# A change to a kernel

A Trainium2 kernel in Tile. Each change is traced through the code before it is run; then its result is given, and at the end why.

## The inputs

From the reference program:

~~~python
kernel_name = 'mk_hybrid_d1_jaxref_r8_64bb93'
~~~

The reference program's inputs, by name, type and shape:

~~~text
L0_attn_a_x: float32 [8, 512, 128]
L0_attn_a_Wq: float32 [128, 128]
L0_attn_a_Wk: float32 [128, 128]
L0_attn_a_Wv: float32 [128, 128]
L0_attn_a_Wb: float32 [16, 128]
L0_attn_a_Wo: float32 [128, 128]
L0_attn_a_conv_q: float32 [128, 4]
L0_attn_a_conv_k: float32 [128, 4]
L0_attn_a_conv_v: float32 [128, 4]
L0_attn_a_o_norm_w: float32 [8]
L0_attn_b_Wq: float32 [128, 128]
L0_attn_b_Wk: float32 [128, 128]
L0_attn_b_Wv: float32 [128, 128]
L0_attn_b_Wo: float32 [128, 128]
L0_attn_b_bo: float32 [128]
L0_ffn_Wg: float32 [128, 8]
L0_ffn_W1: float32 [8, 128, 256]
L0_ffn_W2: float32 [8, 256, 128]
~~~

## The kernel

This version passes the check below. Parts that the changes do not touch are left out, as marked.

~~~python
import math
import re
from contextlib import ExitStack
import concourse.bass as bass
import concourse.tile as tile
from concourse import mybir
from concourse.masks import make_identity
from concourse._compat import with_exitstack
F32 = mybir.dt.float32
BF16 = mybir.dt.bfloat16
I32 = mybir.dt.int32
AF = mybir.ActivationFunctionType
ALU = mybir.AluOpType
AX = mybir.AxisListType
PSUM = bass.MemoryType.PSUM
DRAM = bass.MemoryType.DRAM
P = 128
NH = 16
HD = 8
NB = 8
CH = 64
HB = 4
NE = 8
NF = 256
V1 = HD + 1
TK = 4
SUB = 4
LANES = 4
LEAD = 4
ROWS = 8
AHEAD_BY = 3
GENERAL = 5
SETS = 3
BUSY = 0.7
TAPS_ON = ("DVE", "DVE", "DVE")
TURNED = 1
QUERIES_ON_POOL = ()
ELU_ON_POOL = ()
CORRECTED_ON_POOL = tuple(range(8))
TAPS_ON_PE = 4
SUMS_ON_POOL = ()
PREPARED_ON_POOL = ()
VALUES_ON_POOL = ()
ADDED_ON_PE = ()
AHEAD_OF = 0
PLANS = 4
LANDS = 3.4
PASSES = (
# ... lines 49 to 51 left out
FAVOURED = {
    ("b", 1): -9, ("b", 2): -10, ("b", 4): 13, ("b", 5): -9, ("b", 6): 201, ("b", 7): -13, ("b", 7.5): 9,
    ("beside",): -2, ("f", 3): -4, ("f", 4): 27, ("f", 5): 4, ("f", 6): -3, ("f", 7): 34, ("f", 7.5): -5,
    ("g", 0): 9, ("g", 2): 13, ("g", 3): 32, ("g", 4): -4, ("g", 7): 2, ("outputs",): 17, ("prepare", 2): 3,
    ("prepare", 4): 6, ("prepare", 6): -1, ("recur", 3): -80, ("recur", 5): -11, ("recur", 7): -90,
}
HALVED = (7,)
LN_EPS = 1e-5
ATT_A_EPS = 1e-6
ATT_B_EPS = 1e-5
TABLES = ("exp", "silu", "sqrt")
TABLE_OF = {AF.Exp: "exp", AF.Tanh: "exp", AF.Silu: "silu", AF.Sqrt: "sqrt"}
def snapped(us):
    return math.floor(us * 1e6 + 0.5) / 1e6
class Event:
    at = None
    causes = ()
class Stream:
    def __init__(self, state, key, part, steps):
        self.state, self.key, self.part, self.steps = state, key, part, steps
        self.on = None
        self.done = self.spawned = 0
class Weaver:
    def __init__(self, chains, favoured, ahead=0.0):
        self.chains, self.favoured, self.ahead = chains, favoured, ahead
        self.clock = {}
        self.table = None
        self.stream = Stream(None, (), None, None)
        self.now, self.on, self.lag = 0.0, None, 0.0
        self.since, self.causes = 0.0, []
        self.live = []
        self.steps = []
        self.waiting = None
    def took(self, engine, us, lag=0.1, table=None, lands=0.0):
        start = max(self.clock.get(engine, 0.0), self.now if engine == self.on else self.seen())
        if table and table != self.table:
            self.table = table
            start += 1.3
        start = snapped(start)
        self.clock[engine] = start + us
        step = self.stream.key, self.stream.done
        self.steps.append((engine, us, table, self.waited(engine), step, start))
        self.stream.done += 1
        self.now, self.on, self.lag = start + us + lands, engine, lag
        self.since, self.causes = self.now, [(len(self.steps) - 1, lands, lag, engine)]
    def waited(self, engine=None):
        moved = self.now - self.since
        return [(i, us + moved + (0.0 if on == engine else lag)) for i, us, lag, on in self.causes]
    def seen(self):
        return self.now + self.lag
    def goes_on(self, at):
        if at > self.seen():
            self.now, self.on, self.lag = at, None, 0.0
# ... lines 105 to 112 left out
        for i, us, lag, on in self.causes + [(i, us, 0.0, None) for i, us in causes]:
# ... lines 114 to 117 left out
    def state(self):
        return self.now, self.on, self.lag, self.since, self.causes
    def spawn(self, steps, part=None):
        ended = Event()
        def run():
            yield from steps
            ended.at, ended.causes = self.seen(), self.waited()
        of = self.stream
        self.live.append(Stream(self.state(), (of.key, of.spawned), part or of.part, run()))
        of.spawned += 1
        return ended
    def run(self):
        def start(s):
            at, was_on, lag = s.state[:3]
            if isinstance(s.on, Event):
                return max(at + lag, s.on.at)
            engine = "ACT" if s.on in TABLES else s.on
            at = max(at + (lag if was_on != engine else 0.0), self.clock.get(engine, 0.0))
            return at + (1.3 if s.on in TABLES and s.on != self.table else 0.0)
        def order(s):
            behind = self.chains.get((s.key, s.done), 0.0) + self.favoured.get(s.part, 0)
            return -behind, starts[s]
        while self.live:
# ... lines 141 to 144 left out
            one = min((s for s in able if starts[s] <= soon), key=order)
            if one.on == "PE" and self.waiting:
                self.waiting(starts[one] - self.clock.get("PE", 0.0))
            self.stream = one
# ... lines 149 to 158 left out
    def behind(self):
        length = [step[1] for step in self.steps]
        for n in range(len(length) - 1, -1, -1):
            for i, us in self.steps[n][3]:
                length[i] = max(length[i], self.steps[i][1] + us + length[n])
        return {step[4]: us for step, us in zip(self.steps, length)}
# ... lines 165 to 170 left out
        free = dict.fromkeys(self.clock, end)
# ... lines 172 to 185 left out
class Slots:
    def __init__(self, weaver, pool, shape, key, n, held=None):
        self.weaver, self.pool, self.shape, self.key, self.held = weaver, pool, shape, key, held
        self.free = [(0.0, i) for i in range(n)]
        self.freed = Event()
        self.causes = {i: () for i in range(n)}
        self.taken = {}
    def take(self, name):
        while not self.free:
            yield self.freed
        at, i = min(self.free)
        self.free.remove((at, i))
        self.weaver.joins(at, self.causes[i])
        if self.held:
            t = self.held[i]
        else:
            t = self.pool.tile(self.shape, F32, tag=f"{self.key}{i}", name=f"{self.key}_{name}")
        self.taken[id(t)] = t, i
        return t
    def give(self, t):
        _, i = self.taken.pop(id(t))
        self.free.append((self.weaver.seen(), i))
        self.causes[i] = self.freed.causes = self.weaver.waited()
        self.freed.at = self.weaver.seen()
        self.freed = Event()
class Shape:
    def __init__(self, shape):
        self.shape = tuple(shape)
    def __getitem__(self, index):
        index = index if isinstance(index, tuple) else (index,)
        kept = [
            len(range(*i.indices(n))) if isinstance(i, slice) else 1
            for i, n in zip(index, self.shape) if not isinstance(i, int)
        ]
        return Shape(kept + list(self.shape[len(index) :]))
    def rearrange(self, pattern, **sizes):
        old, new = (
            [part.strip("()").split() for part in re.findall(r"\(.*?\)|\w+", side)]
            for side in pattern.split("->")
        )
        for parts, n in zip(old, self.shape):
            known = math.prod(sizes[p] for p in parts if p in sizes)
            sizes.update({p: n // known for p in parts if p not in sizes})
        return Shape(math.prod(sizes[p] for p in parts) for parts in new)
    def unsqueeze(self, at):
        return Shape(self.shape[:at] + (1,) + self.shape[at:])
    def to_broadcast(self, shape):
        return Shape(shape)
class Quiet:
    def tile(self, shape, *args, **kw):
        return Shape(shape)
    def value_load(self, *args, **kw):
        return 0
    def __getattr__(self, name):
        return self
    def __call__(self, *args, **kw):
        return self
    def __enter__(self):
        return self
    def __exit__(self, *args):
        pass
class Timed:
    def __init__(self, weaver, engine, key):
        self.weaver, self.engine, self.key = weaver, engine, key
    def __getattr__(self, op):
        call = getattr(self.engine, op)
        def issue(*args, **kw):
            r = call(*args, **kw)
            self.weaver.took(*duration(self.key, op, args, kw))
            return r
        return issue
def free_size(ap):
    n = 1
    for d in ap.shape[1:]:
        n *= d
    return n
# ... lines 262 to 296 left out
        for _ in range(n):
# ... lines 298 to 318 left out
):
    nc = tc.nc
    B, T, D = x.shape
    NCH = T // CH
    ND = NH * HD
    const = ctx.enter_context(tc.tile_pool(name="const", bufs=1))
    dram = ctx.enter_context(tc.tile_pool(name="dram", bufs=2, space=DRAM))
    xp = ctx.enter_context(tc.tile_pool(name="xp", bufs=LEAD + 2))
    work = ctx.enter_context(tc.tile_pool(name="work", bufs=1))
    small = ctx.enter_context(tc.tile_pool(name="small", bufs=1))
    pair = ctx.enter_context(tc.tile_pool(name="pair", bufs=2))
    slots = ctx.enter_context(tc.tile_pool(name="slots", bufs=1))
    ps = ctx.enter_context(tc.tile_pool(name="ps", bufs=1, space=PSUM))
    factors = ps.tile([P, 2, 2, SUB, TK, HD], F32, name="factors")
    spawn = weaver.spawn
    pe = Timed(weaver, nc.tensor, "PE")
# ... lines 335 to 339 left out
    ones = const.tile([P, P], BF16, name="ones")
    nc.vector.memset(ones, 1.0)
    wa = const.tile([P, 3 * D + NH], F32, name="wa")
    nc.sync.dma_start(wa, a_wT)
    cw = const.tile([P, 3, 4], F32, name="cw")
    nc.scalar.dma_start(cw, a_conv)
    woa = const.tile([P, D], F32, name="woa")
    nc.scalar.dma_start(woa, a_woT)
    onw = const.tile([P, 1], F32, name="onw")
    nc.scalar.dma_start(onw, a_onorm)
    wg = const.tile([P, NE + 1], F32, name="wg")
    nc.scalar.dma_start(wg[:, 0:NE], f_wg)
    nc.vector.memset(wg[:, NE:], -(float(D) ** -1.5))
    resident = [const.tile([P, 2 * NF], F32, name=f"resident_{e}") for e in range(NE)]
    wb = const.tile([P, 3 * D], F32, name="wb")
    wob = const.tile([P, D], F32, name="wob")
    bob = const.tile([P, D], F32, name="bob")
    ident = const.tile([P, P], F32, name="ident")
    make_identity(nc, ident)
    centre = const.tile([P, P], F32, name="centre")
    nc.vector.tensor_scalar(centre, ident, 1.0 / D, None, ALU.subtract)
    squares = const.tile([P, D], BF16, name="squares")
    nc.vector.tensor_scalar(woa, woa, onw, None, ALU.mult)
    tri = const.tile([P, P], F32, name="tri")
# ... lines 364 to 368 left out
    hmask = const.tile([P, ND + NH], F32, name="hmask")
# ... lines 370 to 380 left out
    rank = const.tile([P, HB, NE], F32, name="rank")
    for e in range(NE):
        nc.vector.memset(rank[:, :, e : e + 1], float(NE - e))
    mhalf = const.tile([P, HB], F32, name="mhalf")
    nc.gpsimd.memset(mhalf, -0.5)
    wc = [resident[NE - 3 + s].rearrange("p (k d) -> p k d", k=4) for s in range(3)]
    late = const.tile([P, NB, 3], F32, name="late")
    nc.gpsimd.memset(late, 0.0)
    halo = const.tile([P, 3, NB, 3], F32, name="halo")
    nc.gpsimd.memset(halo, 0.0)
    sbd = const.tile([P, NB, ND + NH], F32, name="sbd")
    v1s = [const.tile([P, ND + NH], F32, name=f"v1_{i}") for i in range(3)]
    for i in range(3):
        nc.gpsimd.memset(v1s[i][:, ND:], 1.0)
    def held_in(n, shape, key, pool_=slots):
        return Slots(weaver, pool_, shape, key, n)
    banks = held_in(GENERAL, [P, 512], "s", ps)
    long_banks = held_in(7 - GENERAL, [P, 512], "y", ps)
    ys = held_in(4, [P, NB, CH], "y")
    cvs = held_in(2, [P, NB, CH + 3], "cv")
# ... lines 401 to 452 left out
    def centred(w, n, name):
        pt = yield from banks.take(f"cw_{name}")
        yield "PE"
        pe.matmul(pt[:, 0:n], centre, w, start=True, stop=True)
        yield "ACT"
        act.copy(w, pt[:, 0:n])
        banks.give(pt)
    xts = {}
    done = {}
    def fired(*key):
        return done.setdefault(key, Event())
    def fire(*key):
        fired(*key).at, fired(*key).causes = weaver.seen(), weaver.waited()
    def all_of(events):
        for e in events:
            yield e
    def layer_norm(xt, name, tag):
        mean = small.tile([P, HB], F32, tag="mean" + tag, name=f"mean_{name}")
# ... lines 471 to 476 left out
        ss = small.tile([P, HB], F32, tag="ss" + tag, name=f"ss_{name}")
# ... lines 478 to 483 left out
        rs = small.tile([P, 2, HB], F32, tag="rs" + tag, name=f"rs_{name}")
# ... lines 485 to 490 left out
        xn = work.tile([P, HB, D], F32, tag="xn" + tag, name=f"xn_{name}")
# ... lines 492 to 498 left out
    def inverse_deviation(xt, mean, name, tag):
        nb = xt.shape[1]
        ss = small.tile([P, HB], F32, tag="ss" + tag, name=f"ss_{name}")[:, 0:nb]
        for j in range(nb):
            yield "ACT"
            act.activation(
                squares, xt[:, j, :], AF.Square, bias=mean[:, j : j + 1], scale=float(D) ** -0.5,
                accum_out=ss[:, j : j + 1],
            )
        rs = small.tile([P, HB], F32, tag="rs" + tag, name=f"rs_{name}")[:, 0:nb]
        yield "POOL"
        pool.tensor_scalar(rs, ss, LN_EPS, None, ALU.add)
        pool.tensor_tensor(rs, rs, mhalf[:, 0:nb], ALU.pow)
        weaver.took("POOL", 0.8)
        return rs
    def transposed(src, dst, name, n=None):
        n = n or src.shape[1]
        pt = yield from banks.take(f"pt_{name}")
        yield "PE"
        for j in range(n):
            pe.transpose(pt[:, j * P : (j + 1) * P], src[:, j, :], ident)
        yield "ACT"
        act.copy(dst[:, 0 : n * P], pt[:, 0 : n * P])
        banks.give(pt)
    def in_units(dram, c, i):
        return dram[:, c * CH : (c + 1) * CH, :].rearrange("(j i) t d -> i t j d", i=2)[i]
    NS = CH // TK
    ready = {}
    def prepare(c):
        n = f"a{c}"
        scr = dram.tile([3, NB, NH * HD, CH], F32, tag="scr", name=f"scr_{c}")
        scb = dram.tile([NB, NH, CH], F32, tag="scb", name=f"scb_{c}")
        scn = dram.tile([3, NB, NH, CH], F32, tag="scn", name=f"scn_{c}")
        xt = xp.tile([P, HB, D], F32, tag="x", name=f"x_{n}")
# ... lines 533 to 537 left out
        xnT = work.tile([P, NB, CH + 3], F32, tag="xnTa", name=f"xnT_{n}")
# ... lines 539 to 550 left out
        y_of, of = {}, {}
        def taken():
            if c >= AHEAD_BY:
                yield fired("delta", c - AHEAD_BY)
            if c > 0:
                yield fired("backed", c - 1)
            of["qk"] = pair.tile([P, 2, HD, CH], F32, tag="qk", name=f"qk_{c}", bufs=1)
            of["vv"] = pair.tile([P, HD, CH], F32, tag="vv", name=f"vv_{c}", bufs=1)
            of["be"] = pair.tile([P, CH], F32, tag="be", name=f"be_{c}", bufs=1)
            of["kq"] = pair.tile([P, 2, CH, HD], F32, tag="kq", name=f"kq_{c}", bufs=AHEAD_BY)
            of["sq"] = [
                pair.tile([P, CH, HD], F32, tag=f"t8{s}", name=f"sq_{c}_{s}", bufs=1) for s in range(2)
            ]
            of["nrm"] = pair.tile([P, 2, CH], F32, tag="nrm", name=f"nrm_{c}", bufs=AHEAD_BY)
            of["qks"] = pair.tile([P, TK, NS], F32, tag="qk0", name=f"qk0_{c}", bufs=AHEAD_BY)
            fire("room", c)
        room = spawn(taken())
        def over_heads(src, to, i):
            pb = yield from banks.take(f"pn_{n}_{i}")
            bt = yield from ys.take(f"nt_{n}_{i}")
            yield "PE"
            pe.matmul(pb[:NH, :], hmask[:, ND:], src, start=True, stop=True)
            fire("over heads", c, i)
            yield "ACT"
            act.copy(bt[:NH], pb[:NH, :].rearrange("p (b t) -> p b t", b=NB))
            banks.give(pb)
            yield "SP"
            sp.dma_start(scn[i].rearrange("b h t -> h b t"), bt[:NH])
            ys.give(bt)
            yield "SP"
            sp.dma_start(to, scn[i].rearrange("b h t -> (b h) t"))
        def norms_of(s, y):
            yield fired("room", c)
            flat = of["sq"][s].rearrange("p t d -> p (t d)")
            yield "ACT"
            act.activation(flat, y.rearrange("p b t -> p (b t)"), AF.Square)
            fire("squared", c, s)
            nrm = of["nrm"]
            yield from over_heads(flat, nrm[:, s], s)
            yield "DVE"
            dve.tensor_scalar(nrm[:, s], nrm[:, s], ATT_A_EPS * ATT_A_EPS, None, ALU.max)
            fire("norms", c, s)
        def q_by_k():
# ... lines 594 to 596 left out
            pq = pair.tile([P, CH, HD], F32, tag="t80", name=f"pq_{c}", bufs=1)
# ... lines 598 to 600 left out
            for to, i, j in ((0, 0, 0), (1, 1, 1), (2, 1, 0), (3, 2, 3)):
                yield "POOL"
                pool.tensor_tensor(by_step[:, :, to], yq[:, :, :, i], yk[:, :, :, j], ALU.mult)
            ys.give(y_of[0])
            ys.give(y_of[1])
            fire("y free", c)
            yield from over_heads(flat, of["qks"].rearrange("p i s -> p (i s)"), 2)
        def beta():
            pb = yield from banks.take(f"pb_{n}")
            if c > 0:
                yield fired("y free", c - 1)
            bt = yield from ys.take(f"bt_{n}")
            yield "PE"
            pe.matmul(pb[:NH, :], wa[:, 3 * D :], xnT[:, :, 3:], start=True, stop=True)
            fire("projected", c, 3)
            yield "exp"
            act.activation(
                bt[:NH], pb[:NH, :].rearrange("p (b t) -> p b t", b=NB), AF.Tanh, scale=0.5
            )
            banks.give(pb)
            yield "SP"
            sp.dma_start(scb.rearrange("b h t -> h b t"), bt[:NH])
            ys.give(bt)
            yield fired("room", c)
            yield "SP"
            sp.dma_start(of["be"], scb.rearrange("b h t -> (b h) t"))
        def convolved(s):
            if c < TAPS_ON_PE:
                yield tapped[0]
                pp = yield from banks.take(f"pp_{n}_{s}")
                for k in range(4):
                    yield "PE"
                    pe.matmul(
                        pp, wc[s][:, k, :], xnT[:, :, k : k + CH], start=(k == 0), stop=(k == 3)
                    )
                fire("projected", c, s)
                if c > 0:
                    yield fired("y free", c - 1)
                y = yield from ys.take(f"{n}_{s}")
                yield "silu"
                act.activation(y, pp.rearrange("p (b t) -> p b t", b=NB), AF.Silu)
                banks.give(pp)
            else:
                if c == TAPS_ON_PE > 0:
                    ph = yield from banks.take(f"pl_{n}_{s}")
                    yield "PE"
                    pe.matmul(ph[:, 0 : 3 * NB], wa[:, s * D : (s + 1) * D], late, start=True, stop=True)
                    yield "ACT"
                    act.copy(halo[:, s].rearrange("p b t -> p (b t)"), ph[:, 0 : 3 * NB])
                    banks.give(ph)
                pp = yield from banks.take(f"pp_{n}_{s}")
                yield "PE"
                pe.matmul(pp, wa[:, s * D : (s + 1) * D], xnT[:, :, 3:], start=True, stop=True)
                fire("projected", c, s)
                pp3 = pp.rearrange("p (b t) -> p b t", b=NB)
                if c > TAPS_ON_PE:
                    yield fired("halo", c - 1, s)
                cv = yield from cvs.take(f"{n}_{s}")
                yield "POOL"
                pool.tensor_copy(cv[:, :, 0:3], halo[:, s])
                yield "ACT"
                act.copy(cv[:, :, 3:], pp3)
                if c > 0:
                    yield fired("y free", c - 1)
                y = yield from ys.take(f"{n}_{s}")
                yield "ACT"
                act.mul(y, pp3, cw[:, s, 3:4])
                banks.give(pp)
                on = TAPS_ON[s]
                for k in range(3):
                    if on == "DVE":
                        yield "DVE"
                        dve.scalar_tensor_tensor(
                            y, cv[:, :, k : k + CH], cw[:, s, k : k + 1], y, ALU.mult, ALU.add
                        )
                    else:
                        tap = yield from ys.take(f"tap_{n}_{s}_{k}")
                        yield "ACT"
                        act.mul(tap, cv[:, :, k : k + CH], cw[:, s, k : k + 1])
                        yield "POOL"
                        pool.tensor_tensor(y, y, tap, ALU.add)
                        ys.give(tap)
                yield "POOL"
                pool.tensor_copy(halo[:, s], cv[:, :, CH:])
                fire("halo", c, s)
                cvs.give(cv)
                yield "silu"
                act.activation(y, y, AF.Silu)
# ... lines 689 to 707 left out
        def back():
            yield landed[0]
            yield fired("norms", c, 1)
            nrm, be, vv, qks, kq = (of[k] for k in ("nrm", "be", "vv", "qks", "kq"))
            qn, kn = kq[:, 0], kq[:, 1]
            rk = pair.tile([P, CH], F32, tag="rk", name=f"rk_{c}", bufs=1)
            yield "sqrt"
            act.activation(rk, nrm[:, 1], AF.Sqrt, scale=4.0)
            yield "DVE"
            dve.reciprocal(rk, rk)
            br = pair.tile([P, CH], F32, tag="br", name=f"br_{c}", bufs=1)
            yield landed[2]
            yield "DVE"
            dve.scalar_tensor_tensor(br, be, 1.0, rk, ALU.add, ALU.mult)
            dve.scalar_tensor_tensor(rk, br, -2.0, rk, ALU.mult, ALU.mult)
            yield "DVE"
            W = pair.tile([P, CH, 2 * HD], F32, tag="W", name=f"W_{c}", bufs=AHEAD_BY)
            dve.tensor_tensor(W[:, :, 0:HD], kn, rk.unsqueeze(2).to_broadcast([P, CH, HD]), ALU.mult)
            yield landed[1]
            yield "POOL" if c in VALUES_ON_POOL else "DVE"
            (pool if c in VALUES_ON_POOL else dve).tensor_tensor(
                W[:, :, HD:].rearrange("p t m -> p m t"), vv,
                br.unsqueeze(1).to_broadcast([P, HD, CH]), ALU.mult,
            )
            steps = "p (s i) d -> p s i d"
            W4, k4, q4 = (t.rearrange(steps, i=TK) for t in (W, kn, qn))
            W2, k2 = (t.rearrange(steps, i=2) for t in (W, kn))
            NP = CH // 2
            spare = pair.tile([P, CH, HD], F32, tag="spare", name=f"spare_{c}", bufs=1)
            w01 = spare.rearrange("p t d -> p (t d)").rearrange("p (s d) -> p s d", s=NP)
            pr = spare[:, 0:NP]
            kk = pair.tile([P, CH], F32, tag="kk", name=f"kk_{c}", bufs=1)
            yield "DVE"
            dve.tensor_tensor(pr, W2[:, :, 1, 0:HD], k2[:, :, 0, :], ALU.mult)
            yield "DVE"
            dve.tensor_reduce(kk[:, 0:NP], pr, AX.X, ALU.add)
            yield "DVE"
            dve.tensor_tensor(
# ... lines 746 to 757 left out
            yield "DVE"
            dve.tensor_reduce(kk2, pr, AX.X, ALU.add)
            taken = spare.rearrange("p (s i w) d -> p s i (w d)", i=2, w=2)
            for j in range(2):
                yield "POOL" if c in PREPARED_ON_POOL else "DVE"
                (pool if c in PREPARED_ON_POOL else dve).tensor_tensor(
                    taken, W4[:, :, j, :].unsqueeze(2).to_broadcast([P, NS, 2, 2 * HD]),
                    kk2[:, :, :, j].unsqueeze(3).to_broadcast([P, NS, 2, 2 * HD]), ALU.mult,
                )
                yield "DVE"
                dve.tensor_tensor(W4[:, :, 2:4, :], W4[:, :, 2:4, :], taken, ALU.add)
            yield landed[3]
            ready[c] = W4, k4, q4, nrm, qks
            fire("ready", c)
            yield products
# ... lines 773 to 787 left out
                def centring():
                    yield from centred(wg[:, 0:NE], NE, "wg")
                    yield fired("wb")
                    yield from centred(wb, 3 * D, "wb")
                    for e in range(NE):
                        yield fired("expert", e)
                        yield from centred(resident[e][:, 0:NF], NF, f"w1_{e}")
                    fire("resident")
                spawn(centring())
    oTs = {}
    def projections(c, g, Wp, knp):
        pj = yield from pjs.take(f"{c}_{g}")
        kt = yield from kts.take(f"{c}_{g}")
        Wk = factors[:, g % 2, 0]
        def values():
            yield "ACT"
            act.copy(Wk, Wp[:, g * SUB : (g + 1) * SUB, :, 0:HD])
            yield "ACT"
            act.copy(pj[:, :, :, :, HD], Wp[:, g * SUB : (g + 1) * SUB, :, HD:])
            yield "ACT"
            act.copy(kt.rearrange("p s d i -> p s i d"), knp[:, g * SUB : (g + 1) * SUB])
        return pj, Wk, kt, spawn(values(), ("values",))
    def beside(slot, S):
        yield "ACT"
        act.copy(slot, S)
    def recurring():
        after = yield from sts.take("0_0")
        nc.vector.memset(after[:, 0], 0.0)
        for c in range(NCH):
# ... lines 817 to 822 left out
            o = pair.tile([P, CH, HD], F32, tag="o", name=f"o_{c}")
# ... lines 824 to 826 left out
            for g in range(NS // SUB):
# ... lines 828 to 840 left out
                for s in range(SUB):
                    S = st[:, s]
# ... lines 843 to 866 left out
                pjs.give(pj)
                def outputs(
                    st=st, c=c, g=g, s0=s0, op=op, qnp=qnp, vns=vns, vg=vg,
                    copied=None if last else after
                ):
                    def keep():
                        weaver.goes_on(weaver.now + 2.0)
                        if c > 0:
                            yield fired("vn", c - 1)
                        if not vns:
                            vns.append(pair.tile([P, NS, TK, HD], F32, tag="vn", name=f"vn_{c}", bufs=1))
                        yield "ACT"
                        act.copy(vns[0][:, s0 : s0 + SUB], vg)
# ... lines 880 to 914 left out
    def ending(c, vns, o, op, nrm, qk, summed):
# ... lines 916 to 921 left out
        oc = pair.tile([P, NS, TK, HD], F32, tag="so", name=f"oc_{c}", bufs=1)
        dve, on = (pool, "POOL") if c in CORRECTED_ON_POOL else (dve_, "DVE")
# ... lines 924 to 936 left out
        so = pair.tile([P, CH, HD], F32, tag="so", name=f"so_{c}", bufs=1)
# ... lines 938 to 940 left out
        rms = pair.tile([P, CH], F32, tag="rms", name=f"rms_{c}", bufs=1)
        yield "DVE"
        dve.tensor_reduce(rms, so, AX.X, ALU.add)
        dve.scalar_tensor_tensor(rms, nrm[:, 0], ATT_A_EPS * HD * HD, rms, ALU.mult, ALU.add)
        yield "sqrt"
        act.activation(rms, rms, AF.Sqrt, scale=1.0 / HD)
        yield "DVE"
        dve.reciprocal(rms, rms)
        on = pair.tile([P, HD, CH], F32, tag="so", name=f"on_{c}", bufs=1)
        dve.tensor_tensor(
            on.rearrange("p m t -> p t m"), o, rms.unsqueeze(2).to_broadcast([P, CH, HD]), ALU.mult
        )
        if c >= 2:
            yield fired("added", c - 2)
        sco = dram.tile([NB, NH * HD, CH], F32, tag="sco", name=f"sco_{c}")
        yield "SP"
        sp.dma_start(sco.rearrange("b (h m) t -> (b h) m t", m=HD), on)
        oT = work.tile([P, NB, CH], F32, tag="oT", name=f"oT_{c}", bufs=2)
        yield "SP"
# ... lines 960 to 962 left out
    def all_experts(xt, xnT, wk, hots, name, tag, m_):
        nb = xt.shape[1]
        cb = small.tile([P, HB, NE], F32, tag="base" + tag, name=f"cb_{name}")[:, 0:nb]
        yield "DVE"
        dve.tensor_tensor(
            hots, hots, wk.unsqueeze(3).to_broadcast([P, 2, nb, NE]), ALU.mult
        )
        dve.tensor_tensor(
            cb, hots[:, 0], hots[:, 1], ALU.add
        )
        scaled = {}
        scw = dram.tile([NE, HB * P], F32, tag="scw", name=f"scw_{name}")
        def spread():
            pt = yield from banks.take(f"pw_{name}")
            yield "PE"
            pe.transpose(pt[0 : nb * NE, 0:P], cb.rearrange("p b e -> p (b e)"), ident)
            cT = small.tile([HB * NE, P], F32, tag="cT", name=f"cT_{name}", bufs=2)[0 : nb * NE]
            yield "ACT"
            act.copy(cT, pt[0 : nb * NE, 0:P])
            banks.give(pt)
            yield "SP"
            for b in range(nb):
                sp.dma_start(
                    scw[:, b * P : (b + 1) * P], cT[b * NE : (b + 1) * NE]
                )
                last = weaver.now
                weaver.now -= LANDS
            weaver.now = last
# ... lines 991 to 1012 left out
        py = yield from long_banks.take(f"py_{name}")
        summed = None
        for i in range(2 * NE):
# ... lines 1016 to 1022 left out
            if f == 1:
                wts.give(scaled[e])
                if e + 4 < NE:
                    turned[e + 4] = spawn(expert(e + 4))
            def second(i=i, e=e, f=f, ph=ph, hT=hT, before=summed):
                yield "ACT"
                act.activation(hT[:, 0 : nb * P], ph[:, 0 : nb * P], AF.Relu)
                banks.give(ph)
                if before:
                    yield before
                yield "PE"
                pe.matmul(
                    py[:, 0 : nb * P], resident[e][:, NF + f * D : NF + (f + 1) * D], hT[:, 0 : nb * P],
                    start=(i == 0), stop=(i == 2 * NE - 1),
                )
                hTs.give(hT)
# ... lines 1039 to 1053 left out
    def moe(xt, name, tag):
        nb = xt.shape[1]
        xnT_ = yield from xns.take(f"xnT_{name}")
        xnT = xnT_.rearrange("p b d -> p (b d)")
# ... lines 1058 to 1060 left out
        m_ = ms[own]
        pl = yield from long_banks.take(f"pl_{name}")
        yield "PE"
        for j in range(nb):
            pe.matmul(
                pl[:, j * (NE + 1) : (j + 1) * (NE + 1)], xnT[:, j * P : (j + 1) * P], wg,
                start=True, stop=True,
            )
        shape = [P, nb, NE]
        def tl(key):
            return small.tile([P, HB, NE], F32, tag=key + tag, name=f"{key}_{name}")[:, 0:nb]
        def row(key):
            return small.tile([P, HB], F32, tag=key + tag, name=f"{key}_{name}")[:, 0:nb]
        def over_experts(r):
            return r.unsqueeze(2).to_broadcast(shape)
        lg = pl[:, 0 : nb * (NE + 1)].rearrange("p (b e) -> p b e", b=nb)[:, :, 0:NE]
        mean = small.tile([P, HB], F32, tag="mean" + tag, name=f"mean_{name}")[:, 0:nb]
# ... lines 1078 to 1080 left out
        def deviation(tag=tag):
            scales["rs"] = yield from inverse_deviation(xt, mean, name, tag)
        scaling = spawn(deviation())
        hots = small.tile([P, 2, HB, NE], F32, tag="hots" + tag, name=f"hots_{name}")[:, :, 0:nb]
        def first_of_largest(p, k):
            m, hot = row(f"m{k}"), hots[:, k]
            yield "DVE"
            dve.tensor_reduce(m, p, AX.X, ALU.max)
            dve.tensor_tensor(hot, p, over_experts(m), ALU.is_ge)
            dve.tensor_tensor(hot, hot, rank[:, 0:nb], ALU.mult)
            r = row(f"r{k}")
            yield "DVE"
            dve.tensor_reduce(r, hot, AX.X, ALU.max)
            dve.tensor_tensor(hot, hot, over_experts(r), ALU.is_equal)
            return m
        m1 = yield from first_of_largest(lg, 0)
        lg2 = tl("lg2")
        yield "DVE"
        dve.scalar_tensor_tensor(lg2, hots[:, 0], -3.0e38, lg, ALU.mult, ALU.add)
        m2 = yield from first_of_largest(lg2, 1)
        yield fired("resident")
        wk = small.tile([P, 2, HB], F32, tag="wk" + tag, name=f"wk_{name}")[:, :, 0:nb]
        def relative():
            p2 = row("p2")
            yield "DVE"
            dve.tensor_tensor(p2, m2, m1, ALU.subtract)
            yield scaling
            rs = scales["rs"]
            yield "DVE"
            dve.tensor_tensor(p2, p2, rs, ALU.mult)
            yield "exp"
            act.activation(p2, p2, AF.Exp)
            yield "DVE"
            dve.scalar_tensor_tensor(wk[:, 0], p2, 1.0, p2, ALU.add, ALU.max)
            dve.reciprocal(wk[:, 0], wk[:, 0])
            dve.tensor_tensor(wk[:, 1], p2, wk[:, 0], ALU.mult)
            dve.tensor_tensor(wk, wk, rs.unsqueeze(1).to_broadcast([P, 2, nb]), ALU.mult)
        yield from relative()
        long_banks.give(pl)
        yield from all_experts(xt, xnT_, wk, hots, name, tag, m_)
        sets.give(own)
    def add_projected(xt, lhsT, w, name):
        nb = xt.shape[1]
        po = yield from banks.take(f"po_{name}")
        yield "PE"
        whole = name in ADDED_ON_PE
        rows = xt.rearrange("p b d -> p (b d)")
        if whole:
            pe.matmul(po[:, 0 : nb * D], ident, rows, start=True, stop=False)
        start = not whole
        for j in range(nb):
            pe.matmul(
                po[:, j * D : (j + 1) * D], lhsT[:, j], w, start=start, stop=start or j + 1 == nb
            )
        if whole:
            yield "ACT"
            act.copy(rows, po[:, 0 : nb * D])
        else:
            yield "DVE"
            dve.tensor_tensor(rows, rows, po[:, 0 : nb * D], ALU.add)
        banks.give(po)
    def attend(c, lo, i, xnT, rs, nrs, att):
        j = lo + i
        n, at = f"b{c}_{j}", i
        if c > 0:
            yield fired("state", c - 1, j)
        ph = yield from phs.take(n)
        v1 = yield from vs.take(n)
        mn = yield from mns.take(n)
        pp = yield from banks.take(f"pp_{n}")
# ... lines 1151 to 1158 left out
        act.activation(mn, mn, AF.Exp, scale=-1.0)
# ... lines 1160 to 1200 left out
        def by_q_itself():
            pk = yield from banks.take(f"pk_{n}")
            yield "PE"
            pe.matmul(pk[:, 0:D], tri, ph[:, D:], start=True, stop=True)
            yield "DVE"
            dve.tensor_tensor(qs[:, 1024:], pk[:, 0:D], ph[:, 0:D], ALU.mult)
            banks.give(pk)
        def turn():
            yield from transposed(ph.rearrange("p (i d) -> p i d", i=2), qT, f"q_{n}", 1)
        both = [spawn(by_q(g)) for g in range(2)]
# ... lines 1211 to 1233 left out
        sums = nd if c == 0 else pS
# ... lines 1235 to 1246 left out
        def keep():
            if c + 1 < NCH:
                sb = sbd[:, 2 * j : 2 * j + 2, :]
                for i in range(2):
                    rows = slice(i * CH, (i + 1) * CH)
                    pu = yield from banks.take(f"pu_{n}_{i}")
                    yield "PE"
                    pe.matmul(
                        pu[:, 0 : ND + NH], ph[rows, D:], v1[rows], start=True, stop=(c == 0)
                    )
                    if c > 0:
                        pe.matmul(pu[:, 0 : ND + NH], ident, sb[:, i], start=False, stop=True)
                    yield "DVE"
                    dve.tensor_tensor(sb[:, i], pu[:, 0 : ND + NH], hmask, ALU.mult)
                    banks.give(pu)
                fire("state", c, j)
            phs.give(ph)
            vs.give(v1)
        spawn(keep())
    def rows_of(c):
        return (0, HB // 2) if c in HALVED else (0,)
    def linear_attention(c, lo, xt, tag):
        nb = xt.shape[1]
# ... lines 1270 to 1272 left out
        xnT_ = yield from xns.take(f"xnT_{n}")
        xnT = xnT_.rearrange("p b d -> p (b d)")
# ... lines 1275 to 1281 left out
        mean = small.tile([P, HB], F32, tag="mean" + tag, name=f"mean_{n}")[:, 0:nb]
# ... lines 1283 to 1285 left out
        rs = yield from inverse_deviation(xt, mean, n, tag)
        nrs = small.tile([P, HB], F32, tag="nrs" + tag, name=f"nrs_{n}")[:, 0:nb]
# ... lines 1288 to 1293 left out
        yield from all_of([spawn(attend(c, lo, j, xnT, rs, nrs, att)) for j in range(nb)])
# ... lines 1295 to 1315 left out
        xt = xts[c][:, lo : lo + nb]
# ... lines 1317 to 1327 left out
    def keep_busy(gap):
        if gap < 0.6 or not banks.free:
            return
        at, i = min(banks.free)
        gap -= max(0.0, at - weaver.clock.get("PE", 0.0))
        n = int(BUSY * gap / 0.22)
        if n > 0:
            banks.free.remove((at, i))
            pt = ps.tile([P, 4, P], F32, tag=f"s{i}", name="busy")
# ... lines 1337 to 1352 left out
_OUTS = [((8, 512, 128), "float32")]
def kernel(**inputs):
# ... lines 1355 to 1361 left out
    laid = {
# ... lines 1363 to 1366 left out
        "a_onorm": _np.tile(g[a + "o_norm_w"], NH)[:, None],
# ... lines 1368 to 1376 left out
    for name, v in laid.items():
        v = _np.ascontiguousarray(v)
        arrays[f"in_{name}_dram"] = v
        args.append(nc.dram_tensor(f"in_{name}_dram", v.shape, _mybir.dt.from_np(v.dtype), kind="ExternalInput").ap())
    for i, (shape, dtype) in enumerate(_OUTS):
        dt = _mybir.dt.from_np(_np.dtype(dtype))
        args.append(nc.dram_tensor(f"out_{i}_dram", shape, dt, kind="ExternalOutput").ap())
# ... lines 1384 to 1388 left out
~~~

## The check

Each version is built for the chip and then run in the instruction-level simulator with its race detector on. The run must end, and the outputs must be finite and agree with the reference within bounds. A version can fail by a data race, a semaphore race, a deadlock, NaN or inf, wrong values, a read of memory that it has not written, or a refusal by the build. The simulator fills memory that was never written with NaN and refuses most reads of bytes that still belong to an earlier tile. Tile gives a tile its slot at its first write; tiles of one tag take their slots in the order in which the code first writes them, while other ready work may be reordered; a deadlock over slots is found when the kernel is built.

## Change 1, to the kernel above

~~~diff
--- before.py
+++ after.py
@@ -32,15 +32,12 @@
 GENERAL = 5
 SETS = 3
 BUSY = 0.7
-TAPS_ON = ("DVE", "DVE", "DVE")
 TURNED = 1
 QUERIES_ON_POOL = ()
 ELU_ON_POOL = ()
-CORRECTED_ON_POOL = tuple(range(8))
+CORRECTED_ON_POOL = ()
 TAPS_ON_PE = 4
 SUMS_ON_POOL = ()
-PREPARED_ON_POOL = ()
-VALUES_ON_POOL = ()
 ADDED_ON_PE = ()
 AHEAD_OF = 0
 PLANS = 4
@@ -50,10 +47,17 @@
     (35, 0.1, {}),
 )
 FAVOURED = {
-    ("b", 1): -9, ("b", 2): -10, ("b", 4): 13, ("b", 5): -9, ("b", 6): 201, ("b", 7): -13, ("b", 7.5): 9,
-    ("beside",): -2, ("f", 3): -4, ("f", 4): 27, ("f", 5): 4, ("f", 6): -3, ("f", 7): 34, ("f", 7.5): -5,
-    ("g", 0): 9, ("g", 2): 13, ("g", 3): 32, ("g", 4): -4, ("g", 7): 2, ("outputs",): 17, ("prepare", 2): 3,
-    ("prepare", 4): 6, ("prepare", 6): -1, ("recur", 3): -80, ("recur", 5): -11, ("recur", 7): -90,
+    ("b", 0): 365, ("b", 3): 20, ("b", 4): 25, ("b", 5): -8, ("b", 6): -10, ("b", 7): -22, ("b", 7.5): 10,
+    ("beside",): -5,
+    ("ending",): 4,
+    ("f", 0): -43, ("f", 1): 17, ("f", 2): -3, ("f", 3): -3, ("f", 4): -3, ("f", 5): 15, ("f", 6): 309, ("f",
+    7): -32, ("f", 7.5): 29,
+    ("g", 0): -5, ("g", 3): -13, ("g", 4): -37, ("g", 5): -2, ("g", 6): -15, ("g", 7): 321, ("g", 7.5): 170,
+    ("prepare", 0): -5, ("prepare", 1): -2, ("prepare", 2): -22, ("prepare", 3): 10, ("prepare", 5): -6,
+    ("prepare", 7): -10,
+    ("recur", 0): 105, ("recur", 1): 98, ("recur", 2): -19, ("recur", 3): -7, ("recur", 4): 10, ("recur", 5):
+    -47, ("recur", 6): 15, ("recur", 7): -28,
+    ("values",): 14,
 }
 HALVED = (7,)
 LN_EPS = 1e-5
@@ -566,8 +570,8 @@
             fire("room", c)
         room = spawn(taken())
         def over_heads(src, to, i):
+            bt = yield from ys.take(f"nt_{n}_{i}")
             pb = yield from banks.take(f"pn_{n}_{i}")
-            bt = yield from ys.take(f"nt_{n}_{i}")
             yield "PE"
             pe.matmul(pb[:NH, :], hmask[:, ND:], src, start=True, stop=True)
             fire("over heads", c, i)
@@ -606,10 +610,10 @@
             fire("y free", c)
             yield from over_heads(flat, of["qks"].rearrange("p i s -> p (i s)"), 2)
         def beta():
-            pb = yield from banks.take(f"pb_{n}")
             if c > 0:
                 yield fired("y free", c - 1)
             bt = yield from ys.take(f"bt_{n}")
+            pb = yield from banks.take(f"pb_{n}")
             yield "PE"
             pe.matmul(pb[:NH, :], wa[:, 3 * D :], xnT[:, :, 3:], start=True, stop=True)
             fire("projected", c, 3)
@@ -627,6 +631,9 @@
         def convolved(s):
             if c < TAPS_ON_PE:
                 yield tapped[0]
+                if c > 0:
+                    yield fired("y free", c - 1)
+                y = yield from ys.take(f"{n}_{s}")
                 pp = yield from banks.take(f"pp_{n}_{s}")
                 for k in range(4):
                     yield "PE"
@@ -634,9 +641,6 @@
                         pp, wc[s][:, k, :], xnT[:, :, k : k + CH], start=(k == 0), stop=(k == 3)
                     )
                 fire("projected", c, s)
-                if c > 0:
-                    yield fired("y free", c - 1)
-                y = yield from ys.take(f"{n}_{s}")
                 yield "silu"
                 act.activation(y, pp.rearrange("p (b t) -> p b t", b=NB), AF.Silu)
                 banks.give(pp)
@@ -648,44 +652,35 @@
                     yield "ACT"
                     act.copy(halo[:, s].rearrange("p b t -> p (b t)"), ph[:, 0 : 3 * NB])
                     banks.give(ph)
+                if c > 0:
+                    yield fired("y free", c - 1)
+                y = yield from ys.take(f"{n}_{s}")
+                if c > TAPS_ON_PE:
+                    yield fired("halo", c - 1, s)
+                cv = yield from cvs.take(f"{n}_{s}")
                 pp = yield from banks.take(f"pp_{n}_{s}")
                 yield "PE"
                 pe.matmul(pp, wa[:, s * D : (s + 1) * D], xnT[:, :, 3:], start=True, stop=True)
                 fire("projected", c, s)
                 pp3 = pp.rearrange("p (b t) -> p b t", b=NB)
-                if c > TAPS_ON_PE:
-                    yield fired("halo", c - 1, s)
-                cv = yield from cvs.take(f"{n}_{s}")
                 yield "POOL"
                 pool.tensor_copy(cv[:, :, 0:3], halo[:, s])
                 yield "ACT"
                 act.copy(cv[:, :, 3:], pp3)
-                if c > 0:
-                    yield fired("y free", c - 1)
-                y = yield from ys.take(f"{n}_{s}")
                 yield "ACT"
-                act.mul(y, pp3, cw[:, s, 3:4])
-                banks.give(pp)
-                on = TAPS_ON[s]
+                act.mul(pp3, pp3, cw[:, s, 3:4])
                 for k in range(3):
-                    if on == "DVE":
-                        yield "DVE"
-                        dve.scalar_tensor_tensor(
-                            y, cv[:, :, k : k + CH], cw[:, s, k : k + 1], y, ALU.mult, ALU.add
-                        )
-                    else:
-                        tap = yield from ys.take(f"tap_{n}_{s}_{k}")
-                        yield "ACT"
-                        act.mul(tap, cv[:, :, k : k + CH], cw[:, s, k : k + 1])
-                        yield "POOL"
-                        pool.tensor_tensor(y, y, tap, ALU.add)
-                        ys.give(tap)
+                    yield "DVE"
+                    dve.scalar_tensor_tensor(
+                        pp3, cv[:, :, k : k + CH], cw[:, s, k : k + 1], pp3, ALU.mult, ALU.add
+                    )
                 yield "POOL"
                 pool.tensor_copy(halo[:, s], cv[:, :, CH:])
                 fire("halo", c, s)
                 cvs.give(cv)
                 yield "silu"
-                act.activation(y, y, AF.Silu)
+                act.activation(y, pp3, AF.Silu)
+                banks.give(pp)
             yield "SP"
             sp.dma_start(scr[s].rearrange("b c t -> c b t"), y)
             if s < 2:
@@ -710,22 +705,25 @@
             yield fired("norms", c, 1)
             nrm, be, vv, qks, kq = (of[k] for k in ("nrm", "be", "vv", "qks", "kq"))
             qn, kn = kq[:, 0], kq[:, 1]
-            rk = pair.tile([P, CH], F32, tag="rk", name=f"rk_{c}", bufs=1)
+            near = yield from banks.take(f"near_{n}")
+            ri, rk, br, kk = (near[:, i * CH : (i + 1) * CH] for i in range(4))
+            bs = pair.tile([P, CH], F32, tag="bs", name=f"bs_{c}", bufs=1)
             yield "sqrt"
-            act.activation(rk, nrm[:, 1], AF.Sqrt, scale=4.0)
-            yield "DVE"
-            dve.reciprocal(rk, rk)
-            br = pair.tile([P, CH], F32, tag="br", name=f"br_{c}", bufs=1)
+            act.activation(ri, nrm[:, 1], AF.Sqrt, scale=4.0)
+            yield "DVE"
+            dve.reciprocal(ri, ri)
             yield landed[2]
             yield "DVE"
-            dve.scalar_tensor_tensor(br, be, 1.0, rk, ALU.add, ALU.mult)
-            dve.scalar_tensor_tensor(rk, br, -2.0, rk, ALU.mult, ALU.mult)
+            dve.scalar_tensor_tensor(bs, be, 1.0, ri, ALU.add, ALU.mult)
+            dve.scalar_tensor_tensor(rk, bs, -2.0, ri, ALU.mult, ALU.mult)
+            yield "ACT"
+            act.copy(br, bs)
             yield "DVE"
             W = pair.tile([P, CH, 2 * HD], F32, tag="W", name=f"W_{c}", bufs=AHEAD_BY)
             dve.tensor_tensor(W[:, :, 0:HD], kn, rk.unsqueeze(2).to_broadcast([P, CH, HD]), ALU.mult)
             yield landed[1]
-            yield "POOL" if c in VALUES_ON_POOL else "DVE"
-            (pool if c in VALUES_ON_POOL else dve).tensor_tensor(
+            yield "DVE"
+            dve.tensor_tensor(
                 W[:, :, HD:].rearrange("p t m -> p m t"), vv,
                 br.unsqueeze(1).to_broadcast([P, HD, CH]), ALU.mult,
             )
@@ -736,7 +734,6 @@
             spare = pair.tile([P, CH, HD], F32, tag="spare", name=f"spare_{c}", bufs=1)
             w01 = spare.rearrange("p t d -> p (t d)").rearrange("p (s d) -> p s d", s=NP)
             pr = spare[:, 0:NP]
-            kk = pair.tile([P, CH], F32, tag="kk", name=f"kk_{c}", bufs=1)
             yield "DVE"
             dve.tensor_tensor(pr, W2[:, :, 1, 0:HD], k2[:, :, 0, :], ALU.mult)
             yield "DVE"
@@ -759,13 +756,14 @@
             dve.tensor_reduce(kk2, pr, AX.X, ALU.add)
             taken = spare.rearrange("p (s i w) d -> p s i (w d)", i=2, w=2)
             for j in range(2):
-                yield "POOL" if c in PREPARED_ON_POOL else "DVE"
-                (pool if c in PREPARED_ON_POOL else dve).tensor_tensor(
+                yield "DVE"
+                dve.tensor_tensor(
                     taken, W4[:, :, j, :].unsqueeze(2).to_broadcast([P, NS, 2, 2 * HD]),
                     kk2[:, :, :, j].unsqueeze(3).to_broadcast([P, NS, 2, 2 * HD]), ALU.mult,
                 )
                 yield "DVE"
                 dve.tensor_tensor(W4[:, :, 2:4, :], W4[:, :, 2:4, :], taken, ALU.add)
+            banks.give(near)
             yield landed[3]
             ready[c] = W4, k4, q4, nrm, qks
             fire("ready", c)
@@ -938,7 +936,8 @@
         dve = dve_
         yield "ACT"
         act.activation(so, o, AF.Square)
-        rms = pair.tile([P, CH], F32, tag="rms", name=f"rms_{c}", bufs=1)
+        near = yield from banks.take(f"rms_{c}")
+        rms = near[:, 0:CH]
         yield "DVE"
         dve.tensor_reduce(rms, so, AX.X, ALU.add)
         dve.scalar_tensor_tensor(rms, nrm[:, 0], ATT_A_EPS * HD * HD, rms, ALU.mult, ALU.add)
@@ -950,6 +949,7 @@
         dve.tensor_tensor(
             on.rearrange("p m t -> p t m"), o, rms.unsqueeze(2).to_broadcast([P, CH, HD]), ALU.mult
         )
+        banks.give(near)
         if c >= 2:
             yield fired("added", c - 2)
         sco = dram.tile([NB, NH * HD, CH], F32, tag="sco", name=f"sco_{c}")
@@ -960,16 +960,8 @@
         sp.dma_start(oT, sco.rearrange("b c t -> c b t"))
         oTs[c] = oT.rearrange("p (j i) t -> p j (i t)", i=2)
         fire("delta", c)
-    def all_experts(xt, xnT, wk, hots, name, tag, m_):
+    def all_experts(xt, xnT, cb, name, m_):
         nb = xt.shape[1]
-        cb = small.tile([P, HB, NE], F32, tag="base" + tag, name=f"cb_{name}")[:, 0:nb]
-        yield "DVE"
-        dve.tensor_tensor(
-            hots, hots, wk.unsqueeze(3).to_broadcast([P, 2, nb, NE]), ALU.mult
-        )
-        dve.tensor_tensor(
-            cb, hots[:, 0], hots[:, 1], ALU.add
-        )
         scaled = {}
         scw = dram.tile([NE, HB * P], F32, tag="scw", name=f"scw_{name}")
         def spread():
@@ -1067,8 +1059,13 @@
                 start=True, stop=True,
             )
         shape = [P, nb, NE]
-        def tl(key):
-            return small.tile([P, HB, NE], F32, tag=key + tag, name=f"{key}_{name}")[:, 0:nb]
+        used = [HB * (NE + 1)]
+        def near(*sizes):
+            n = math.prod(sizes)
+            used[0] += n
+            t = pl[:, used[0] - n : used[0]]
+            names = " ".join("abc"[: len(sizes)])
+            return t.rearrange(f"p ({names}) -> p {names}", **dict(zip("abc", sizes))) if len(sizes) > 1 else t
         def row(key):
             return small.tile([P, HB], F32, tag=key + tag, name=f"{key}_{name}")[:, 0:nb]
         def over_experts(r):
@@ -1082,42 +1079,50 @@
             scales["rs"] = yield from inverse_deviation(xt, mean, name, tag)
         scaling = spawn(deviation())
         hots = small.tile([P, 2, HB, NE], F32, tag="hots" + tag, name=f"hots_{name}")[:, :, 0:nb]
+        marked = near(nb, NE)
         def first_of_largest(p, k):
-            m, hot = row(f"m{k}"), hots[:, k]
+            m = near(nb) if k else row(f"m{k}")
             yield "DVE"
             dve.tensor_reduce(m, p, AX.X, ALU.max)
-            dve.tensor_tensor(hot, p, over_experts(m), ALU.is_ge)
-            dve.tensor_tensor(hot, hot, rank[:, 0:nb], ALU.mult)
+            dve.tensor_tensor(marked, p, over_experts(m), ALU.is_ge)
+            dve.tensor_tensor(marked, marked, rank[:, 0:nb], ALU.mult)
             r = row(f"r{k}")
             yield "DVE"
-            dve.tensor_reduce(r, hot, AX.X, ALU.max)
-            dve.tensor_tensor(hot, hot, over_experts(r), ALU.is_equal)
+            dve.tensor_reduce(r, marked, AX.X, ALU.max)
+            dve.tensor_tensor(hots[:, k], marked, over_experts(r), ALU.is_equal)
             return m
         m1 = yield from first_of_largest(lg, 0)
-        lg2 = tl("lg2")
+        lg2 = small.tile([P, HB, NE], F32, tag="lg2" + tag, name=f"lg2_{name}")[:, 0:nb]
         yield "DVE"
         dve.scalar_tensor_tensor(lg2, hots[:, 0], -3.0e38, lg, ALU.mult, ALU.add)
         m2 = yield from first_of_largest(lg2, 1)
         yield fired("resident")
-        wk = small.tile([P, 2, HB], F32, tag="wk" + tag, name=f"wk_{name}")[:, :, 0:nb]
+        wk = near(2, nb)
         def relative():
-            p2 = row("p2")
-            yield "DVE"
-            dve.tensor_tensor(p2, m2, m1, ALU.subtract)
+            apart, p2 = near(nb), row("p2")
+            yield "DVE"
+            dve.tensor_tensor(apart, m2, m1, ALU.subtract)
             yield scaling
             rs = scales["rs"]
             yield "DVE"
-            dve.tensor_tensor(p2, p2, rs, ALU.mult)
+            dve.tensor_tensor(apart, apart, rs, ALU.mult)
             yield "exp"
-            act.activation(p2, p2, AF.Exp)
-            yield "DVE"
-            dve.scalar_tensor_tensor(wk[:, 0], p2, 1.0, p2, ALU.add, ALU.max)
+            act.activation(p2, apart, AF.Exp)
+            yield "DVE"
+            dve.tensor_scalar(wk[:, 0], p2, 1.0, None, ALU.add)
             dve.reciprocal(wk[:, 0], wk[:, 0])
             dve.tensor_tensor(wk[:, 1], p2, wk[:, 0], ALU.mult)
             dve.tensor_tensor(wk, wk, rs.unsqueeze(1).to_broadcast([P, 2, nb]), ALU.mult)
         yield from relative()
+        cb = small.tile([P, HB, NE], F32, tag="base" + tag, name=f"cb_{name}")[:, 0:nb]
+        yield "DVE"
+        weighed = near(2, nb, NE)
+        dve.tensor_tensor(
+            weighed, hots, wk.unsqueeze(3).to_broadcast([P, 2, nb, NE]), ALU.mult
+        )
+        dve.tensor_reduce(cb, weighed.rearrange("p k b e -> p b e k"), AX.X, ALU.add)
         long_banks.give(pl)
-        yield from all_experts(xt, xnT_, wk, hots, name, tag, m_)
+        yield from all_experts(xt, xnT_, cb, name, m_)
         sets.give(own)
     def add_projected(xt, lhsT, w, name):
         nb = xt.shape[1]
@@ -1247,18 +1252,19 @@
         def keep():
             if c + 1 < NCH:
                 sb = sbd[:, 2 * j : 2 * j + 2, :]
+                pu = yield from banks.take(f"pu_{n}")
+                pu2 = pu[:, 0 : 2 * (ND + NH)].rearrange("p (i e) -> p i e", i=2)
+                yield "PE"
                 for i in range(2):
                     rows = slice(i * CH, (i + 1) * CH)
-                    pu = yield from banks.take(f"pu_{n}_{i}")
-                    yield "PE"
-                    pe.matmul(
-                        pu[:, 0 : ND + NH], ph[rows, D:], v1[rows], start=True, stop=(c == 0)
-                    )
-                    if c > 0:
-                        pe.matmul(pu[:, 0 : ND + NH], ident, sb[:, i], start=False, stop=True)
-                    yield "DVE"
-                    dve.tensor_tensor(sb[:, i], pu[:, 0 : ND + NH], hmask, ALU.mult)
-                    banks.give(pu)
+                    pe.matmul(pu2[:, i], ph[rows, D:], v1[rows], start=True, stop=(c == 0))
+                if c > 0:
+                    pe.matmul(pu2, ident, sb, start=False, stop=True)
+                yield "DVE"
+                dve.tensor_tensor(
+                    sb, pu2, hmask.unsqueeze(1).to_broadcast([P, 2, ND + NH]), ALU.mult
+                )
+                banks.give(pu)
                 fire("state", c, j)
             phs.give(ph)
             vs.give(v1)
~~~

### Trace

1. Hunks in order.
- Constants: `TAPS_ON`, `PREPARED_ON_POOL`, `VALUES_ON_POOL` removed; `CORRECTED_ON_POOL` emptied.
- `FAVOURED`: new priorities, which alter the issue order.
- `over_heads`, `beta`: the `ys` slot is taken before the `banks` slot.
- `convolved`: `y` and `cv` are taken before `pp`; the taps now accumulate in place in PSUM `pp3`; `banks.give(pp)` moves after the Silu.
- `back`: `ri`, `rk`, `br`, `kk` become 64-column slices of one PSUM bank `near`; new SBUF tile `bs`; `banks.give(near)` at the end.
- `ending`: `rms` becomes `near[:, 0:CH]` in a bank.
- `all_experts`: the building of `cb` moves into `moe`.
- `moe`: `marked`, `m2`, `wk`, `apart`, `weighed` are carved from the spare columns of `pl`; `lg2` stays in SBUF.
- `keep` in `attend`: one bank `pu` holds both halves as `pu2` [P, 2, 144], written by two matmuls with `start=True`, then one identity matmul with `start=False`.

2. Constants. The printed uses of the three removed names (`on = TAPS_ON[s]`, the `VALUES_ON_POOL` and `PREPARED_ON_POOL` lines) are all removed by the diff. With `CORRECTED_ON_POOL = ()` the line `dve, on = ...` picks `dve_` for every c; the lines that use it are left out.

3. Order of takes. Can a stream hold a bank while waiting for a `ys` slot whose holder waits for a bank? After the change `over_heads`, `beta` and `convolved` take the SBUF slot first and the bank last, so no new cycle arises among them. `back` holds `near` across `yield landed[2]` and `yield landed[1]`, one of 5 banks; what fires those events, and `run`, are left out. The other 4 banks still rotate.

4. `convolved`, c ≥ 4. `act.copy(cv[:, :, 3:], pp3)` reads the projection, then `act.mul(pp3, pp3, cw[:, s, 3:4])` scales it in place as fp32, a legal PSUM write. Tile tracks the read before the write on the tile `pp`. Each tap `scalar_tensor_tensor(pp3, cv[...], cw[...], pp3, ...)` has `cv` and `cw` in SBUF and one PSUM input. The Trainium skill, "PSUM — Partial Sum Buffer", allows a VectorE instruction at most one tensor input from PSUM, and this meets it. The two `pool.tensor_copy` lines touch only `cv` and `halo`. `y` is now first written by `act.activation(y, pp3, AF.Silu)`, before the DMA reads it.

5. `back`. Slices: `ri` 0:64, `rk` 64:128, `br` 128:192, `kk` 192:256 of 512 columns. `ri` is written by the Sqrt, `bs` from (`be` SBUF, `ri` PSUM), `rk` from (`bs` SBUF, `ri` PSUM), `br` by `act.copy(br, bs)`. The values equal the old ones: br = (be+1)·ri, rk = −2·br·ri. The `W` products pair SBUF `kn` or `vv` with one PSUM input. `kk[:, 0:NP]` is written by `tensor_reduce` before the left-out lines 746 to 757, which cannot be checked. The last reader `kk2` precedes `banks.give(near)`, and no Pool branch remains on these operands.

6. `ending`. `tensor_reduce(rms, so, ...)` writes all 64 columns first; the following DVE lines combine SBUF `nrm` or `o` with PSUM `rms`, one PSUM input each. `dve = dve_` stands above them. The give follows the last read.

7. `moe`, columns of `pl` for nb = 4: logits 0:36, `used` starts at 36; `marked` 36:68, `m2` 68:72, `wk` 72:80, `apart` 80:84, `weighed` 84:148, all under 512 and disjoint. For nb = 2 the sizes halve and logits end at 18. PSUM inputs per instruction: for k = 0, `p = lg` is PSUM and `m` is `row("m0")` in SBUF; for k = 1, `lg2` is SBUF and `m` is PSUM; `marked` pairs with SBUF `rank` and `r`; `m2 − m1`, `apart·rs`, `p2·wk[:, 0]`, `wk·rs`, `hots·wk` each have one. Is `max` safely dropped? max(p2+1, p2) = p2+1 for p2 ≥ 0, so the value is unchanged. `cb` sums `weighed` over k, the old `hots[:, 0] + hots[:, 1]`, and `long_banks.give(pl)` comes after it. This hunk closes.

8. `keep`, shapes. ND + NH = 128 + 16 = 144, so `pu2[:, 0]` is columns 0:144 (bytes 0 to 576) and `pu2[:, 1]` is columns 144:288 (bytes 576 to 1152), both in one 2 KiB bank, all 128 partitions. With T = 512 and CH = 64, NCH = 8 and the body runs for c = 0..6. The trips: i = 0 uses `rows` 0:64, i = 1 uses `rows` 64:128, for both `ph[rows, D:]` and `v1[rows]`.

9. Do the two matmuls conflict in the bank? Their operands start at partitions 0 and 64 with K = 64, so they sit in row tiles 0 and 64. The Trainium skill, "TensorE: Matmul & The Clock Gate", states that the row position follows the operands' start partition, that matmuls in different row groups run concurrently a few nanoseconds apart, and that they start and end in program order. That order does not keep the second from starting while the first still writes. The Trainium skill, "PSUM — Partial Sum Buffer", states that different row tiles cannot access one bank at once, that software must synchronise them, and that such writes in one tiling mode into one bank × quadrant raise the collision error. The code issues the two under a single `yield "PE"`, back to back. Tile gives two TensorE instructions queue order only, so no data dependency adds a wait. The old code took `banks.take(f"pu_{n}_{i}")` per half, with the DVE read and the slot release between any reuse; that separation left with the removed block. The pair is unordered on one bank, first at c = 0, j = 0.

10. Accumulation for c ≥ 1. Matmul i = 0 clears the bank's written-bits and sets columns 0:144. Matmul i = 1 has `start=True` too, so it clears the whole bank on all four quadrants and sets only 144:288. Then `pe.matmul(pu2, ident, sb, start=False, stop=True)` adds on 144:288 but overwrites 0:144 with the old `sb[:, 0]`. At c = 0 no accumulation follows and both halves are right; at c = 1 `sb[:, 0]` stays the chunk-0 state; at c = 6 it is still that state. Even batch rows lose all later updates, so on a chip outputs from c = 2 on are finite but wrong.

11. Weighing. Steps 2 to 7 found no fault in the printed lines. Two faults stand in `keep`, both present on every schedule. The same-bank writes from row tiles 0 and 64 are met at c = 0; the cleared written-bits take effect at c = 1. The forecast is that the version fails first on the PSUM bank conflict, with wrong values as the outcome behind it.

Verdict before the run: it fails with a data race (chance of passing: 2 in 100).

### Result

The version failed with a data race.

~~~text
PsumBankConflict: PSUM bank conflict (core 0): PE WRITE(s_pu_b0_2_2234) and the earlier PE WRITE(s_pu_b0_2_2234) both use PSUM bank 5, partitions 0-31, and nothing orders them: the earlier instruction is PE instruction #935 and engine PE is only synchronized with PE instructions through #932. PSUM collision: two Tensor Engine matmuls from different row tiles (stationary operands at SBUF partitions 0 and 64, tiling mode 64x128) write the same PSUM bank quadrant (partitions 0-127 and 0-127) without ordering. The PE array runs different row tiles of one tiling mode concurrently; on trn2 this is NRT error 1004 (PSUM_COLLISION) at 4 or more fp32 columns per matmul and silently wrong sums at 1-2 columns.
Prior Instruction I-2237 :  PE Matmult wait:S[DVE_49]>=411 out=[dt.float32@s_pu_b0_2_2234_set:[[512, 128], [1, 144]]] in=[dt.float32@v1_0_138_set:[[144, 64], [1, 144]], dt.float32@ph_b0_2_2118_set+128:[[256, 64], [1, 128]]] start_tensor_calc=True stop_tensor_calc=True tile_size=(64, 128) tile_position=(0, 0) 
Current Instruction I-2238 :  PE Matmult out=[dt.float32@s_pu_b0_2_2234_set+144:[[512, 128], [1, 144]]] in=[dt.float32@v1_0_138_set+9216:[[144, 64], [1, 144]], dt.float32@ph_b0_2_2118_set+16512:[[256, 64], [1, 128]]] start_tensor_calc=True stop_tensor_calc=True tile_size=(64, 128) tile_position=(64, 0)  update:S[PE_49]+=3
~~~

## Trying a fix

Step 9 found it, in `keep`. `s_pu_b0_2_2234` is `pu` at c = 0, j = 2; I-2237 and I-2238 are trips i = 0 and 1, tile positions (0, 0) and (64, 0). PE #935 is unordered beyond #932. Step 10's cleared written-bits need mending too.

~~~diff
--- before.py
+++ after.py
@@ -1254,15 +1254,13 @@
                 sb = sbd[:, 2 * j : 2 * j + 2, :]
                 pu = yield from banks.take(f"pu_{n}")
-                pu2 = pu[:, 0 : 2 * (ND + NH)].rearrange("p (i e) -> p i e", i=2)
-                yield "PE"
+                pu1 = pu[:, 0 : ND + NH]
                 for i in range(2):
                     rows = slice(i * CH, (i + 1) * CH)
-                    pe.matmul(pu2[:, i], ph[rows, D:], v1[rows], start=True, stop=(c == 0))
-                if c > 0:
-                    pe.matmul(pu2, ident, sb, start=False, stop=True)
-                yield "DVE"
-                dve.tensor_tensor(
-                    sb, pu2, hmask.unsqueeze(1).to_broadcast([P, 2, ND + NH]), ALU.mult
-                )
+                    yield "PE"
+                    pe.matmul(pu1, ph[rows, D:], v1[rows], start=True, stop=(c == 0))
+                    if c > 0:
+                        pe.matmul(pu1, ident, sb[:, i], start=False, stop=True)
+                    yield "DVE"
+                    dve.tensor_tensor(sb[:, i], pu1, hmask, ALU.mult)
                 banks.give(pu)
                 fire("state", c, j)
~~~

Both halves use the same 144 columns, so the second matmul must wait for the DVE read of the first half, which itself waited for PE. Each identity matmul now adds before the other half clears any bits. Still one bank is taken per call. The altered issue order could expose a fault in the later, not yet simulated parts, such as the PSUM slices of `moe` or `back`; that risk is modest. Chance of passing: 86 in 100.

The patched version passed the check.

The pass bears out the forecast: the halves in `keep` no longer race, and the values agree, though not on a chip. The patch cures both faults: the shared columns put a DVE read between the halves. It gives up the overlap of the halves, the joint identity matmul and the joint masking; one bank per call stays. The PSUM slices in `moe` and `back` passed with the whole, and no run tested them alone.

## Why change 1 failed

The rule that decides the case is the PSUM rule of step 9: different row tiles of one tiling mode may not write one bank × quadrant at once, and software must order them. At 144 columns a chip would raise the collision error, status 1004.

In the earlier kernel `banks.take(f"pu_{n}_{i}")` gave each half its own tile: in another bank, or in the same one only after the DVE read that came before `banks.give(pu)`.

The second fault falls under the written-bits rule: `start=True` clears the bits of the whole bank in every quadrant it writes, so it must not be issued there while an earlier group still accumulates. The patched version keeps to this. The fault of step 10 never showed in a run, since the bank conflict ended the failing one.

The trace in hindsight. Step 9 decided it: operands at partitions 0 and 64, one bank, no wait. Its rule and the missing wait hold.

One detail is false: step 9 says "first at c = 0, j = 0"; the message names `s_pu_b0_2`, which is c = 0, j = 2.

Steps 2, 3 and 5 left open the left-out lines of `ending`, `run` and `back`. The patched version differs from the failing one only in `keep`, so those hunks pass the simulator's check together with the rest. Step 10 follows from the rule on written-bits.

To carry over. When a change packs several matmul outputs into one PSUM bank, check the start partition of each matmul's operands, because writes of different row tiles of one tiling mode to one bank × quadrant need a wait or an explicit drain between them, the wait explicit or from a data dependency as in the patch; separate banks avoid the need. Also check whether a later `start=True` clears the written-bits of a group that still accumulates in that bank.
